# A change to a kernel

A Trainium2 kernel in raw Bass. Each change is traced through the code before it is run; then its result is given, and at the end why.

## The inputs

From the reference program:

~~~python
kernel_name = 'mk_gnn_resnorm_d1_gnn_r8_d41a4d'
_drawn_inputs = setup_inputs
def setup_inputs(seed: int=0):
    np.random.seed(seed)
    _w = jnp.asarray
    def _rec_inputs():
        import jax
        import jax.numpy as jnp
        _gk = jax.random.key(seed)
        x = -0.0001978 + 0.9998 * jax.random.normal(jax.random.fold_in(_gk, 1), (12500, 64), jnp.float32)
        _s = jax.random.randint(jax.random.fold_in(_gk, 2), (100000,), 0, 12500, jnp.int32)
        _d = jax.random.randint(jax.random.fold_in(_gk, 3), (100000,), 0, 12500, jnp.int32)
        _loop = jnp.arange(12500, dtype=jnp.int32)
        src = jnp.concatenate([_s, _d, _loop])
        dst = jnp.concatenate([_d, _s, _loop])
        _o = jnp.argsort(dst, stable=True)
        src = src[_o]
        dst = dst[_o]
        edge_attr_64 = 5.93493e-05 + 1.00006 * jax.random.normal(jax.random.fold_in(_gk, 11), (212500, 64), jnp.float32)
        return (x, src, dst, edge_attr_64)
    x, src, dst, edge_attr_64 = _rec_inputs()
    def _L0_gnn_setup():
        import jax, jax.numpy as jnp
        import numpy as np
        N = 12500
        E = 150000
        D = 64
        def leaky_relu(x, slope=0.2):
            return jnp.where(x >= 0, x, slope * x)
        key = jax.random.key(seed)
        ks = jax.random.split(key, 10)
        indices = jax.random.randint(ks[0], (2, E), 0, N, dtype=jnp.int64)
        features = jax.random.normal(ks[1], (N, D), dtype=jnp.float32)
        e_r = jax.random.normal(ks[2], (E, D), dtype=jnp.float32)
        s = 1.0 / np.sqrt(D)
        W1_w = jax.random.normal(ks[3], (D, D), dtype=jnp.float32) * s
        W1_b = jax.random.normal(ks[4], (D,), dtype=jnp.float32) * s
        W2_w = jax.random.normal(ks[5], (D, D), dtype=jnp.float32) * s
        W2_b = jax.random.normal(ks[6], (D,), dtype=jnp.float32) * s
        Watt_w = jax.random.normal(ks[7], (D, D), dtype=jnp.float32) * s
        Watt_b = jax.random.normal(ks[8], (D,), dtype=jnp.float32) * s
        return {'indices': indices, 'features': features, 'e_r': e_r, 'num_nodes': N, 'W1_w': W1_w, 'W1_b': W1_b, 'W2_w': W2_w, 'W2_b': W2_b, 'Watt_w': Watt_w, 'Watt_b': Watt_b}
    _L0_gnn_all = _L0_gnn_setup()
    _L0_gnn_in = {k: v for k, v in _L0_gnn_all.items() if k in ('W1_w', 'W1_b', 'W2_w', 'W2_b', 'Watt_w', 'Watt_b')}
    del _L0_gnn_all
    return {'x': x, 'src': src, 'dst': dst, 'edge_attr_64': edge_attr_64, 'L0_gnn_W1_w': _L0_gnn_in['W1_w'], 'L0_gnn_W1_b': _L0_gnn_in['W1_b'], 'L0_gnn_W2_w': _L0_gnn_in['W2_w'], 'L0_gnn_W2_b': _L0_gnn_in['W2_b'], 'L0_gnn_Watt_w': _L0_gnn_in['Watt_w'], 'L0_gnn_Watt_b': _L0_gnn_in['Watt_b']}
def setup_inputs(seed=0):
    import zlib
    import numpy as np
    out = dict(_drawn_inputs(seed))
    spreads = {}
    factors = {'L0_gnn_Watt_b': 4.767}
    for name, (base, spread) in spreads.items():
        noise = np.random.default_rng([zlib.crc32(name.encode()), seed]).standard_normal(out[name].shape)
        drawn = base * np.exp(spread * noise) if base else spread * noise
        out[name] = jnp.asarray(drawn.astype(out[name].dtype))
    for name, factor in factors.items():
        out[name] = (out[name] * factor).astype(out[name].dtype)
    return out
~~~

## The kernel

This version passes the check below. Parts that the changes do not touch are left out, as marked.

~~~python
from contextlib import ExitStack
import concourse.bass as bass
from concourse import mybir
ALU = mybir.AluOpType
ACT = mybir.ActivationFunctionType
AX = mybir.AxisListType
F32 = mybir.dt.float32
BF16 = mybir.dt.bfloat16
I32 = mybir.dt.int32
P = 128
MAIN = 16
TAIL = 3
TILES = MAIN + TAIL
CHUNK = 4
SEARCH_ROW = 1700
STEP = 7
MASKED = float(2 ** 100)
LOWEST = -3.0e38
SLOPE = 0.2
EPS_ALPHA = 1e-9
EPS_NORM = 1e-5
def gnn_layer(nc, x, src, dst, edge_attr, w1, b1, w2, b2, watt, batt, out):
    N, D = x.shape
    E, = src.shape
    BLOCKS = (N + P - 1) // P
    LAST_NODES = N - (BLOCKS - 1) * P
    WINDOW = TILES * P
    ROWS = E // SEARCH_ROW
    STEPS = BLOCKS // STEP
    CHUNKS = [range(a, min(a + CHUNK, TILES)) for a in range(0, TILES, CHUNK)]
    NC = len(CHUNKS)
    LOADS = 6
    assert D == 64 and ROWS * SEARCH_ROW == E and STEPS * STEP == BLOCKS
    assert BLOCKS % 2 == 0 and BLOCKS + 1 <= P and ROWS <= P and E >= WINDOW
    with ExitStack() as ctx:
        def sb(name, shape, dt=F32):
            return ctx.enter_context(nc.sbuf_tensor(name, shape, dt))
        def bank(name, dt=F32):
            return ctx.enter_context(nc.psum_tensor(name, [P, 512 * 4 // mybir.dt.size(dt)], dt))
        def sem(name):
            return ctx.enter_context(nc.semaphore(name))
        table = nc.dram_tensor("table", (N, 2 * D), F32, kind="Internal").ap()
        ident = sb("ident", [P, P])
        ident16 = sb("ident16", [P, P], BF16)
        iota_f = sb("iota_f", [P, P])
        iota_i = sb("iota_i", [P, P], I32)
        sel = sb("sel", [3 * TILES, TILES, P], BF16)
# ... lines 48 to 60 left out
        negbig = sb("negbig", [P, 1])
# ... lines 62 to 83 left out
        got = [sb(f"got{q}", [P, TILES, 2 * D]) for q in range(2)]
        base = sb("base", [P, 1])
        dst_rel = [sb(f"dst_rel{q}", [P, TILES]) for q in range(2)]
        hot = [sb(f"hot{q}", [P, TILES, P]) for q in range(2)]
        hotT = [sb(f"hotT{q}", [P, TILES, P], BF16) for q in range(2)]
        mask = [sb(f"mask{q}", [P, TILES, P], BF16) for q in range(2)]
        raw = [sb(f"raw{q}", [P, TILES]) for q in range(2)]
        scaled = sb("scaled", [P, TILES])
        score = sb("score", [P, TILES])
        score3 = sb("score3", [P, TILES, 3], BF16)
        rest1 = sb("rest1", [P, TILES])
        rest2 = sb("rest2", [P, TILES])
        score3T = sb("score3T", [3 * TILES, P], BF16)
# ... lines 97 to 101 left out
        edge_max = sb("edge_max", [P, TILES])
        below_max = sb("below_max", [P, TILES])
        arg = sb("arg", [P, TILES])
        weighted = sb("weighted", [P, TILES, D + 1])
        den = sb("den", [P, 1])
        rden = sb("rden", [P, 1])
# ... lines 108 to 110 left out
        z1 = sb("z1", [P, D])
        z2 = sb("z2", [P, D])
# ... lines 113 to 119 left out
        ps_hotT = [bank(f"ps_hotT{i}") for i in range(2)]
        ps_sc = [bank(f"ps_sc{i}") for i in range(2)]
        ps_acc = bank("ps_acc")
        ps_misc = bank("ps_misc")
        m_sT = ps_misc[:, 0:64]
# ... lines 125 to 131 left out
        pool_c = sem("pool_c")
# ... lines 133 to 150 left out
        hot_built = sem("hot_built")
        hotT_ps = sem("hotT_ps")
        hotT_sb = sem("hotT_sb")
# ... lines 154 to 158 left out
        split_done = sem("split_done")
        sT_ps = sem("sT_ps")
        sT_sb = sem("sT_sb")
        sc_ready = sem("sc_ready")
# ... lines 163 to 165 left out
        arg_done = sem("arg_done")
        exp_done = sem("exp_done")
        weights_done = sem("weights_done")
        summed = sem("summed")
# ... lines 170 to 179 left out
        own = {name: sem(f"dve_{name}") for name in
               ("rel", "base", "scaled", "score", "s0", "r1", "s1", "r2", "nmax", "m0", "q1", "m1", "q2",
                "emax", "bmax", "den", "rden", "z1", "z2", "y", "bn", "aggr")}
        block = ctx.enter_context(nc.Block())
        def pipeline(e, step):
            step(0, 0)
            step(1, 1)
            with e.Fori(1, BLOCKS // 2 - 1) as pair:
                for q in range(2):
                    step(pair * 2 + q, q)
            step(BLOCKS - 2, 0)
            step(BLOCKS - 1, 1)
        def known(b):
            return isinstance(b, int)
        def half(b, q):
            return b // 2 if known(b) else (b - q) // 2
# ... lines 196 to 244 left out
        def _(pool):
            pool.memset(x_sb[:, BLOCKS - 1, :], 0.0).then_inc(pool_c, 1)
            pool.dma_start(table[:, D:2 * D], x).then_inc(x_copied, 16)
            pool.memset(ident[:, :], 0.0).then_inc(pool_c, 1)
            pool.wait_ge(pool_c, 2)
            pool.affine_select(out=ident[:, :], in_=ident[:, :], compare_op=ALU.not_equal, fill=1.0,
                               base=0, pattern=[[-1, P]], channel_multiplier=1).then_inc(pool_c, 1)
            pool.iota(iota_i[:, :], pattern=[[1, P]], base=0, channel_multiplier=0).then_inc(pool_c, 1)
            pool.iota(bound_i[:, :], pattern=[[0, 1]], base=0, channel_multiplier=P).then_inc(pool_c, 1)
            pool.iota(bound_row_i[:, :], pattern=[[P, P]], base=0, channel_multiplier=0).then_inc(pool_c, 1)
            pool.memset(sel[:, :, :], 1.0).then_inc(pool_c, 1)
            pool.wait_ge(pool_c, 7)
            pool.affine_select(out=sel[:, :, :], in_=sel[:, :, :], compare_op=ALU.is_ge, fill=0.0,
                               base=0, pattern=[[-3, TILES], [0, P]], channel_multiplier=1).then_inc(pool_c, 1)
            pool.wait_ge(pool_c, 8)
            pool.affine_select(out=sel[:, :, :], in_=sel[:, :, :], compare_op=ALU.is_ge, fill=0.0,
                               base=2, pattern=[[3, TILES], [0, P]], channel_multiplier=-1).then_inc(pool_c, 1)
            for q in range(2):
                pool.memset(got[q][:, MAIN:TILES, :], 0.0).then_inc(pool_c, 1)
            pool.wait_ge(pool_c, 11)
            pool.wait_ge(row_ready, 1)
            pool.indirect_dma_start(rows_i[0:BLOCKS + 1, :], None, dst.rearrange("(r c) -> r c", r=ROWS),
                                    bass.IndirectOffsetOnAxis(ap=row_idx[0:BLOCKS + 1, :], axis=0),
                                    bounds_check=ROWS - 1, oob_is_err=True).then_inc(rows_got, 16)
            pool.wait_ge(windows_ready, 1)
            pool.wait_ge(x_copied, 16)
            pool.wait_ge(h_out, 16 * (STEPS + 1))
            def gather(b, q):
                pool.wait_ge(loaded[q], (half(b, q) + 1) * (16 * LOADS))
                if not known(b) or b >= 2:
                    pool.wait_ge(weights_done, (b - 1) * NC)
                n = pool.value_load(count_i[0:1, bass.ds(b, 1)] if not known(b) else count_i[0:1, b:b + 1],
                                    min_val=0, max_val=E)
                for c, tiles in enumerate(CHUNKS):
                    for g in tiles:
                        def one():
                            pool.indirect_dma_start(got[q][:, g, :], None, table,
                                                    bass.IndirectOffsetOnAxis(ap=src_i[q][:, g:g + 1], axis=0),
                                                    bounds_check=N - 1, oob_is_err=True)\
                                .then_inc(gathered[q][c], 16)
# ... lines 285 to 290 left out
                                pool.inc_swdge_sem([gathered[q][c]], [16], mode="add")
            pipeline(pool, gather)
        @block.scalar
        def _(act):
# ... lines 295 to 297 left out
            act.wait_ge(first_ps, 1)
            act.activation(first_row[0:1, :], ps_acc[0:1, 128:256], ACT.Copy).then_inc(first_ready, 1)
            with act.Fori(0, STEPS) as s:
                act.wait_ge(xT_ps, s + 1)
                act.activation(xT[:, 0:4, :], ps_hd[0][0:D, :].rearrange("p (b n) -> p b n", n=P), ACT.Copy)
                act.activation(xT[:, 4:STEP, :],
                               ps_hd[1][0:D, 0:(STEP - 4) * P].rearrange("p (b n) -> p b n", n=P),
                               ACT.Copy).then_inc(xT_sb, 1)
            def copy_hot(b, q):
                for c, tiles in enumerate(CHUNKS):
                    act.wait_ge(hotT_ps, b * NC + (c + 1))
                    a, z = tiles[0], tiles[-1] + 1
                    ps = ps_hotT[(q + c) % 2][:, 0:(z - a) * P].rearrange("p (g e) -> p g e", e=P)
                    act.activation(hotT[q][:, a:z, :], ps, ACT.Copy)
                    act.activation(mask[q][:, a:z, :], ps, ACT.Identity, bias=negbig[:, 0:1],
                                   scale=MASKED).then_inc(hotT_sb, 1)
            def tanh(b, q, c):
                a, z = CHUNKS[c][0], CHUNKS[c][-1] + 1
                act.wait_ge(added, b * NC + (c + 1))
                act.activation(edge[q][:, a:z, :], edge[q][:, a:z, :], ACT.Tanh).then_inc(tanh_done, 1)
            def weigh(b, q):
                act.wait_ge(arg_done, b + 1)
                if not known(b) or b >= 1:
                    act.wait_ge(summed, b)
                act.activation(weighted[:, :, D], arg[:, :], ACT.Exp).then_inc(exp_done, 1)
                act.wait_ge(exp_done, b + 1)
                for c, tiles in enumerate(CHUNKS):
                    for g in tiles:
                        last = act.activation(weighted[:, g, 0:D], got[q][:, g, D:2 * D], ACT.Copy,
                                              scale=weighted[:, g, D:D + 1])
                    last.then_inc(weights_done, 1)
            def finish(b):
                act.wait_ge(spT_ps, b + 1)
                act.activation(sum_prodT[:, :], m_spT, ACT.Copy).then_inc(spT_sb, 1)
            def behind(b, q, part):
                if part == 0:
                    act.wait_ge(sT_ps, b + 1)
                    act.activation(score3T[:, :], m_sT.bitcast(BF16)[0:3 * TILES, :], ACT.Copy).then_inc(sT_sb, 1)
                elif part == 1:
                    weigh(b, q)
                else:
                    finish(b)
            copy_hot(0, 0)
            def step(b, q):
                lag = not known(b) or b >= 1
                if lag:
                    behind(b - 1, 1 - q, 0)
                tanh(b, q, 0)
                tanh(b, q, 1)
                tanh(b, q, 2)
                if lag:
                    behind(b - 1, 1 - q, 1)
                tanh(b, q, 3)
                if not known(b) or b + 1 < BLOCKS:
                    copy_hot(b + 1, 1 - q)
                tanh(b, q, 4)
                if lag:
                    behind(b - 1, 1 - q, 2)
            pipeline(act, step)
            for part in range(3):
                behind(BLOCKS - 1, 1, part)
            act.wait_ge(y_done, BLOCKS)
            act.activation(std[:, :], stats[:, :, 1], ACT.Sqrt, bias=eps_col[:, 0:1]).then_inc(std_ready, 1)
        @block.tensor
        def _(pe):
            pe.wait_ge(pool_c, 3)
            pe.wait_ge(w_in, 16 * 6)
            pe.transpose(ps_misc[0:D, 0:D], watt_sb[:, :], ident[0:D, 0:D])
# ... lines 366 to 381 left out
            def project(s):
# ... lines 383 to 385 left out
                for k in range(STEP):
                    last = pe.matmul(ps_sc[1][:, k * D:(k + 1) * D], xT[:, k, :], wattT[:, :],
                                     start=True, stop=True)
                last.then_inc(h_ps, 1)
            for s in range(STEPS):
                transpose_x(s)
                project(s)
            def transpose_hot(b, q):
                for c, tiles in enumerate(CHUNKS):
                    pe.wait_ge(hot_built, b * NC + (c + 1))
                    if not known(b) or b * NC + c >= 2:
                        pe.wait_ge(hotT_sb, b * NC + (c - 1))
                    for k, g in enumerate(tiles):
                        last = pe.transpose(ps_hotT[(q + c) % 2][:, k * P:(k + 1) * P], hot[q][:, g, :], ident[:, :])
                    last.then_inc(hotT_ps, 1)
            def expand(b, q, c):
                if c == 0:
                    pe.wait_ge(hotT_sb, (b + 1) * NC)
                if not known(b) or b * NC + c >= 2:
                    pe.wait_ge(hd_used, b * NC + (c - 1))
                for k, g in enumerate(CHUNKS[c]):
                    for part in range(3):
                        rhs = h3[:, b, part, :] if known(b) else \
                            h3[:, bass.ds(b, 1), part, :].rearrange("p a d -> p (a d)")
                        last = pe.matmul(ps_hd[(q + c) % 2][:, k * D:(k + 1) * D], hotT[q][:, g, :], rhs,
                                         start=(part == 0), stop=(part == 2))
                last.then_inc(hd_ready, 1)
            def transpose_scores(b):
                pe.wait_ge(pool_c, 11)
                pe.wait_ge(split_done, b + 1)
                pe.transpose(m_sT.bitcast(BF16)[0:3 * TILES, :], score3[:, :, :].rearrange("p g s -> p (g s)"),
                             ident16[:, :]).then_inc(sT_ps, 1)
            def spread_scores(b, q):
                pe.wait_ge(sT_sb, b + 1)
                for c, tiles in enumerate(CHUNKS):
                    if not known(b) or b * NC + c >= 2:
                        pe.wait_ge(sc_used, b * NC + (c - 1))
                    for k, g in enumerate(tiles):
                        last = pe.matmul(ps_sc[(q + c) % 2][:, k * P:(k + 1) * P], sel[:, g, :], score3T[:, :],
                                         start=True, stop=True)
                    last.then_inc(sc_ready, 1)
            def spread_max(b, q):
                pe.wait_ge(max_split, b + 1)
                for g in range(TILES):
                    last = pe.matmul(m_max[:, 3 * g:3 * g + 3], hotT[q][:, g, :], max3[:, :],
                                     start=True, stop=True)
                last.then_inc(max_ps, 1)
            def sum_edges(b, q):
                if not known(b) or b >= 1:
                    pe.wait_ge(h_neigh_done, b)
                for c, tiles in enumerate(CHUNKS):
                    pe.wait_ge(weights_done, b * NC + (c + 1))
                    for g in tiles:
                        last = pe.matmul(ps_acc[:, 0:D + 1], hot[q][:, g, :], weighted[:, g, :],
                                         start=(g == 0), stop=(g == TILES - 1))
                last.then_inc(summed, 1)
            def finish(b):
                pe.wait_ge(sp_done, b + 1)
                pe.transpose(m_spT, sum_prod[:, :], ident[:, :]).then_inc(spT_ps, 1)
                pe.wait_ge(spT_sb, b + 1)
                pe.matmul(m_out, sum_prodT[:, :], w12T[:, :], start=True, stop=True).then_inc(out_ps, 1)
            pe.wait_ge(h3_ready, 1)
            transpose_hot(0, 0)
            def step(b, q):
                lag = not known(b) or b >= 1
                expand(b, q, 0)
                if lag:
                    transpose_scores(b - 1)
                    spread_scores(b - 1, 1 - q)
                expand(b, q, 1)
                if lag:
                    spread_max(b - 1, 1 - q)
                expand(b, q, 2)
                expand(b, q, 3)
                if lag:
                    sum_edges(b - 1, 1 - q)
                if not known(b) or b + 1 < BLOCKS:
                    transpose_hot(b + 1, 1 - q)
                expand(b, q, 4)
                if lag:
                    finish(b - 1)
            pipeline(pe, step)
# ... lines 468 to 471 left out
            sum_edges(b, 1)
            finish(b)
        @block.vector
        def _(dve):
            done = [0]
            def link(ins):
                done[0] += 1
                ins.then_inc(dve_c, 1)
                dve.wait_ge(dve_c, done[0])
            dve.memset(ones[:, :], 1.0)
            dve.memset(negbig[:, :], -MASKED)
# ... lines 483 to 485 left out
            dve.wait_ge(pool_c, 11)
            dve.tensor_copy(ident16[:, :], ident[:, :])
            dve.tensor_copy(iota_f[:, :], iota_i[:, :])
# ... lines 489 to 524 left out
            dve.wait_ge(h3_ready, 1)
            def chain(name, ins, count):
                ins.then_inc(own[name], 1)
                dve.wait_ge(own[name], count + 1)
            def build_hot(b, q):
                dve.wait_ge(loaded[q], (half(b, q) + 1) * (16 * LOADS))
                if not known(b) or b >= 2:
                    dve.wait_ge(summed, b - 1)
                chain("rel", dve.tensor_scalar(dst_rel[q][:, :], dst_i[q][:, :], base[:, 0:1], None,
                                               ALU.subtract), b)
                chain("base", dve.tensor_scalar(base[:, :], base[:, :], float(P), None, ALU.add), b)
                for c, tiles in enumerate(CHUNKS):
                    for g in tiles:
                        last = dve.tensor_scalar(hot[q][:, g, :], iota_f[:, :], dst_rel[q][:, g:g + 1], None,
                                                 ALU.is_equal)
                    last.then_inc(hot_built, 1)
            def add(b, q, c):
                a, z = CHUNKS[c][0], CHUNKS[c][-1] + 1
                dve.wait_ge(gathered[q][c], (half(b, q) + 1) * (16 * (z - a)))
                dve.tensor_tensor(edge[q][:, a:z, :], edge[q][:, a:z, :], got[q][:, a:z, 0:D],
                                  ALU.add).then_inc(added, 1)
            def dot(b, q, c):
                a, z = CHUNKS[c][0], CHUNKS[c][-1] + 1
                dve.wait_ge(tanh_done, b * NC + (c + 1))
                dve.wait_ge(hd_ready, b * NC + (c + 1))
                ps = ps_hd[(q + c) % 2][:, 0:(z - a) * D].rearrange("p (g d) -> p g d", d=D)
                dve.tensor_tensor(edge[q][:, a:z, :], edge[q][:, a:z, :], ps, ALU.mult).then_inc(hd_used, 1)
                dve.wait_ge(hd_used, b * NC + (c + 1))
                dve.tensor_reduce(raw[q][:, a:z], edge[q][:, a:z, :], AX.X, ALU.add).then_inc(scored, 1)
            def split_scores(b, q):
                dve.wait_ge(scored, (b + 1) * NC)
                chain("scaled", dve.tensor_scalar(scaled[:, :], raw[q][:, :], D ** -0.5, None, ALU.mult), b)
                chain("score", dve.scalar_tensor_tensor(out=score[:, :], in0=scaled[:, :], scalar=SLOPE,
                                                        in1=scaled[:, :], op0=ALU.mult, op1=ALU.max), b)
                chain("s0", dve.tensor_copy(score3[:, :, 0], score[:, :]), b)
                chain("r1", dve.tensor_tensor(rest1[:, :], score[:, :], score3[:, :, 0], ALU.subtract), b)
                chain("s1", dve.tensor_copy(score3[:, :, 1], rest1[:, :]), b)
                chain("r2", dve.tensor_tensor(rest2[:, :], rest1[:, :], score3[:, :, 1], ALU.subtract), b)
                dve.tensor_copy(score3[:, :, 2], rest2[:, :]).then_inc(split_done, 1)
            def take_max(b, q):
                for c, tiles in enumerate(CHUNKS):
                    n = len(tiles) * P
                    dve.wait_ge(pool_c, 11)
                    dve.wait_ge(sc_ready, b * NC + (c + 1))
                    m = mask[q][:, tiles[0]:tiles[-1] + 1, :].rearrange("p g e -> p (g e)")
                    dve.tensor_tensor_reduce(
                        out=m, in0=ps_sc[(q + c) % 2][:, 0:n], in1=m,
                        scale=1.0, scalar=LOWEST, op0=ALU.add, op1=ALU.max,
                        accum_out=chunk_max[:, c:c + 1]).then_inc(sc_used, 1)
                dve.wait_ge(sc_used, (b + 1) * NC)
                chain("nmax", dve.tensor_reduce(node_max[:, :], chunk_max[:, :], AX.X, ALU.max), b)
                chain("m0", dve.tensor_copy(max3[:, 0:1], node_max[:, :]), b)
                chain("q1", dve.tensor_tensor(mrest1[:, :], node_max[:, :], max3[:, 0:1], ALU.subtract), b)
                chain("m1", dve.tensor_copy(max3[:, 1:2], mrest1[:, :]), b)
                chain("q2", dve.tensor_tensor(mrest2[:, :], mrest1[:, :], max3[:, 1:2], ALU.subtract), b)
                dve.tensor_copy(max3[:, 2:3], mrest2[:, :]).then_inc(max_split, 1)
            def exponents(b):
                dve.wait_ge(max_ps, b + 1)
                chain("emax", dve.tensor_reduce(edge_max[:, :], m_max.rearrange("p (g s) -> p g s", s=3),
                                                AX.X, ALU.add), b)
                chain("bmax", dve.tensor_tensor(below_max[:, :], score[:, :], edge_max[:, :], ALU.subtract), b)
                dve.tensor_scalar(arg[:, :], below_max[:, :], 0.0, None, ALU.min).then_inc(arg_done, 1)
            def at(t, b):
                return t[:, b, :] if known(b) else t[:, bass.ds(b, 1), :].rearrange("p a d -> p (a d)")
            def neighbours(b):
                dve.wait_ge(summed, b + 1)
                chain("den", dve.tensor_scalar(den[:, :], ps_acc[:, D:D + 1], EPS_ALPHA, None, ALU.add), b)
                chain("rden", dve.reciprocal(rden[:, :], den[:, :]), b)
                dve.tensor_scalar(h_neigh[:, :], ps_acc[:, 0:D], rden[:, 0:1], None, ALU.mult)\
                    .then_inc(h_neigh_done, 1)
                dve.wait_ge(h_neigh_done, b + 1)
                dve.tensor_tensor(sum_prod[:, 0:D], h_neigh[:, :], at(x_sb, b), ALU.add)
                dve.tensor_tensor(sum_prod[:, D:2 * D], h_neigh[:, :], at(x_sb, b), ALU.mult).then_inc(sp_done, 1)
            def residual(b):
                dve.wait_ge(out_ps, b + 1)
                chain("z1", dve.tensor_tensor(z1[:, :], m_out, b12[:, :], ALU.add), b)
                chain("z2", dve.scalar_tensor_tensor(out=z2[:, :], in0=z1[:, :], scalar=SLOPE, in1=z1[:, :],
                                                     op0=ALU.mult, op1=ALU.max), b)
                chain("y", dve.tensor_tensor(y_new[:, :], at(x_sb, b), z2[:, :], ALU.add), b)
                dve.tensor_copy(at(y_sb, b), y_new[:, :])
                dve.bn_stats(bn6[:, :], y_new[:, :]).then_inc(own["bn"], 1)
                dve.wait_ge(pool_c, 11)
                dve.wait_ge(own["bn"], b + 1)
                chain("aggr", dve.bn_aggr(mean_var[:, :], bn6[:, :]), b)
                dve.tensor_copy(at(stats, b), mean_var[:, :]).then_inc(y_done, 1)
            build_hot(0, 0)
            def step(b, q):
                lag = not known(b) or b >= 1
                add(b, q, 0)
                if lag:
                    split_scores(b - 1, 1 - q)
                add(b, q, 1)
                dot(b, q, 0)
                if lag:
                    take_max(b - 1, 1 - q)
                add(b, q, 2)
                dot(b, q, 1)
                if lag:
                    exponents(b - 1)
                add(b, q, 3)
                dot(b, q, 2)
                if not known(b) or b + 1 < BLOCKS:
                    build_hot(b + 1, 1 - q)
                dot(b, q, 3)
                if lag:
                    neighbours(b - 1)
                add(b, q, 4)
                dot(b, q, 4)
                if lag:
                    residual(b - 1)
            pipeline(dve, step)
            b = BLOCKS - 1
            split_scores(b, 1)
# ... lines 638 to 648 left out
_INS = ['x', 'src', 'dst', 'edge_attr_64', 'L0_gnn_W1_w', 'L0_gnn_W1_b', 'L0_gnn_W2_w', 'L0_gnn_W2_b',
        'L0_gnn_Watt_w', 'L0_gnn_Watt_b']
def kernel(**inputs):
# ... lines 652 to 656 left out
    for name in _INS:
        a = _np.ascontiguousarray(inputs[name])
        arrays[f"in_{name}"] = a
        args.append(nc.dram_tensor(f"in_{name}", a.shape, mybir.dt.from_np(a.dtype), kind="ExternalInput").ap())
    args.append(nc.dram_tensor("out_0", arrays["in_x"].shape, F32, kind="ExternalOutput").ap())
# ... lines 662 to 665 left out
~~~

## The check

Each version is built for the chip and then run in the instruction-level simulator with its race detector on. The run must end, and the outputs must be finite and agree with the reference within bounds. A version can fail by a data race, a semaphore race, a deadlock, NaN or inf, wrong values, a read of memory that it has not written, or a refusal by the build. The simulator fills memory that was never written with NaN and refuses most reads of bytes that still belong to an earlier tile.

## Change 1, to the kernel above

~~~diff
--- before.py
+++ after.py
@@ -42,9 +42,9 @@
         table = nc.dram_tensor("table", (N, 2 * D), F32, kind="Internal").ap()
         ident = sb("ident", [P, P])
         ident16 = sb("ident16", [P, P], BF16)
-        iota_f = sb("iota_f", [P, P])
+        iota_h = sb("iota_h", [P, P], BF16)
         iota_i = sb("iota_i", [P, P], I32)
-        sel = sb("sel", [3 * TILES, TILES, P], BF16)
+        sel = sb("sel", [TILES, TILES, P])
         x_sb = sb("x_sb", [P, BLOCKS, D])
         y_sb = sb("y_sb", [P, BLOCKS, D])
         h3 = sb("h3", [P, BLOCKS, 3, D], BF16)
@@ -58,7 +58,6 @@
         b1_bc = sb("b1_bc", [P, D])
         b2_bc = sb("b2_bc", [P, D])
         b12 = sb("b12", [P, D])
-        negbig = sb("negbig", [P, 1])
         eps_col = sb("eps_col", [P, 1])
         ones = sb("ones", [P, 1])
         rows_i = sb("rows_i", [P, SEARCH_ROW], I32)
@@ -81,28 +80,24 @@
         src_i = [sb(f"src_i{q}", [P, TILES], I32) for q in range(2)]
         dst_i = [sb(f"dst_i{q}", [P, TILES], I32) for q in range(2)]
         edge = [sb(f"edge{q}", [P, TILES, D]) for q in range(2)]
-        got = [sb(f"got{q}", [P, TILES, 2 * D]) for q in range(2)]
+        got = [sb(f"got{q}", [P, TILES, 2 * D + 1]) for q in range(2)]
         base = sb("base", [P, 1])
         dst_rel = [sb(f"dst_rel{q}", [P, TILES]) for q in range(2)]
-        hot = [sb(f"hot{q}", [P, TILES, P]) for q in range(2)]
+        mask = [sb(f"mask{q}", [P, TILES, P], BF16) for q in range(2)]
+        maskT = [sb(f"maskT{q}", [P, TILES, P], BF16) for q in range(2)]
         hotT = [sb(f"hotT{q}", [P, TILES, P], BF16) for q in range(2)]
-        mask = [sb(f"mask{q}", [P, TILES, P], BF16) for q in range(2)]
         raw = [sb(f"raw{q}", [P, TILES]) for q in range(2)]
         scaled = sb("scaled", [P, TILES])
         score = sb("score", [P, TILES])
-        score3 = sb("score3", [P, TILES, 3], BF16)
-        rest1 = sb("rest1", [P, TILES])
-        rest2 = sb("rest2", [P, TILES])
-        score3T = sb("score3T", [3 * TILES, P], BF16)
+        scoreT = sb("scoreT", [TILES, P])
         chunk_max = sb("chunk_max", [P, NC])
         node_max = sb("node_max", [P, 1])
         max3 = sb("max3", [P, 3], BF16)
         mrest1 = sb("mrest1", [P, 1])
         mrest2 = sb("mrest2", [P, 1])
         edge_max = sb("edge_max", [P, TILES])
-        below_max = sb("below_max", [P, TILES])
         arg = sb("arg", [P, TILES])
-        weighted = sb("weighted", [P, TILES, D + 1])
+        weight = sb("weight", [P, TILES, P])
         den = sb("den", [P, 1])
         rden = sb("rden", [P, 1])
         h_neigh = sb("h_neigh", [P, D])
@@ -117,11 +112,11 @@
         rstd = sb("rstd", [P, BLOCKS])
         xT = sb("xT", [D, STEP, P])
         ps_hd = [bank(f"ps_hd{i}") for i in range(2)]
-        ps_hotT = [bank(f"ps_hotT{i}") for i in range(2)]
+        ps_maskT = [bank(f"ps_maskT{i}", BF16) for i in range(2)]
         ps_sc = [bank(f"ps_sc{i}") for i in range(2)]
         ps_acc = bank("ps_acc")
         ps_misc = bank("ps_misc")
-        m_sT = ps_misc[:, 0:64]
+        m_sT = ps_misc[0:TILES, 384:384 + P]
         m_max = ps_misc[:, 64:64 + 3 * TILES]
         m_spT = ps_misc[:, 128:256]
         m_out = ps_misc[:, 256:256 + D]
@@ -148,15 +143,15 @@
         h3_ready = sem("h3_ready")
         loaded = [sem(f"loaded{q}") for q in range(2)]
         gathered = [[sem(f"gathered{q}_{c}") for c in range(NC)] for q in range(2)]
-        hot_built = sem("hot_built")
-        hotT_ps = sem("hotT_ps")
-        hotT_sb = sem("hotT_sb")
+        mask_built = sem("mask_built")
+        maskT_ps = sem("maskT_ps")
+        maskT_sb = sem("maskT_sb")
         hd_ready = sem("hd_ready")
         hd_used = sem("hd_used")
         added = sem("added")
         tanh_done = sem("tanh_done")
         scored = sem("scored")
-        split_done = sem("split_done")
+        score_done = sem("score_done")
         sT_ps = sem("sT_ps")
         sT_sb = sem("sT_sb")
         sc_ready = sem("sc_ready")
@@ -164,7 +159,6 @@
         max_split = sem("max_split")
         max_ps = sem("max_ps")
         arg_done = sem("arg_done")
-        exp_done = sem("exp_done")
         weights_done = sem("weights_done")
         summed = sem("summed")
         h_neigh_done = sem("h_neigh_done")
@@ -178,8 +172,8 @@
         normed = sem("normed")
         stored = sem("stored")
         own = {name: sem(f"dve_{name}") for name in
-               ("rel", "base", "scaled", "score", "s0", "r1", "s1", "r2", "nmax", "m0", "q1", "m1", "q2",
-                "emax", "bmax", "den", "rden", "z1", "z2", "y", "bn", "aggr")}
+               ("rel", "base", "scaled", "nmax", "m0", "q1", "m1", "q2",
+                "emax", "den", "rden", "z1", "z2", "y", "bn", "aggr")}
         block = ctx.enter_context(nc.Block())
         def pipeline(e, step):
             step(0, 0)
@@ -252,16 +246,13 @@
             pool.iota(iota_i[:, :], pattern=[[1, P]], base=0, channel_multiplier=0).then_inc(pool_c, 1)
             pool.iota(bound_i[:, :], pattern=[[0, 1]], base=0, channel_multiplier=P).then_inc(pool_c, 1)
             pool.iota(bound_row_i[:, :], pattern=[[P, P]], base=0, channel_multiplier=0).then_inc(pool_c, 1)
-            pool.memset(sel[:, :, :], 1.0).then_inc(pool_c, 1)
+            pool.memset(sel[:, :, :], 0.0).then_inc(pool_c, 1)
             pool.wait_ge(pool_c, 7)
-            pool.affine_select(out=sel[:, :, :], in_=sel[:, :, :], compare_op=ALU.is_ge, fill=0.0,
-                               base=0, pattern=[[-3, TILES], [0, P]], channel_multiplier=1).then_inc(pool_c, 1)
-            pool.wait_ge(pool_c, 8)
-            pool.affine_select(out=sel[:, :, :], in_=sel[:, :, :], compare_op=ALU.is_ge, fill=0.0,
-                               base=2, pattern=[[3, TILES], [0, P]], channel_multiplier=-1).then_inc(pool_c, 1)
+            pool.affine_select(out=sel[:, :, :], in_=sel[:, :, :], compare_op=ALU.not_equal, fill=1.0,
+                               base=0, pattern=[[-1, TILES], [0, P]], channel_multiplier=1).then_inc(pool_c, 1)
             for q in range(2):
-                pool.memset(got[q][:, MAIN:TILES, :], 0.0).then_inc(pool_c, 1)
-            pool.wait_ge(pool_c, 11)
+                pool.memset(got[q][:, MAIN:TILES, 0:2 * D], 0.0).then_inc(pool_c, 1)
+            pool.wait_ge(pool_c, 10)
             pool.wait_ge(row_ready, 1)
             pool.indirect_dma_start(rows_i[0:BLOCKS + 1, :], None, dst.rearrange("(r c) -> r c", r=ROWS),
                                     bass.IndirectOffsetOnAxis(ap=row_idx[0:BLOCKS + 1, :], axis=0),
@@ -271,14 +262,14 @@
             pool.wait_ge(h_out, 16 * (STEPS + 1))
             def gather(b, q):
                 pool.wait_ge(loaded[q], (half(b, q) + 1) * (16 * LOADS))
-                if not known(b) or b >= 2:
-                    pool.wait_ge(weights_done, (b - 1) * NC)
                 n = pool.value_load(count_i[0:1, bass.ds(b, 1)] if not known(b) else count_i[0:1, b:b + 1],
                                     min_val=0, max_val=E)
                 for c, tiles in enumerate(CHUNKS):
+                    if not known(b) or b >= 2:
+                        pool.wait_ge(summed, (b - 2) * NC + (c + 1))
                     for g in tiles:
                         def one():
-                            pool.indirect_dma_start(got[q][:, g, :], None, table,
+                            pool.indirect_dma_start(got[q][:, g, 0:2 * D], None, table,
                                                     bass.IndirectOffsetOnAxis(ap=src_i[q][:, g:g + 1], axis=0),
                                                     bounds_check=N - 1, oob_is_err=True)\
                                 .then_inc(gathered[q][c], 16)
@@ -303,59 +294,59 @@
                 act.activation(xT[:, 4:STEP, :],
                                ps_hd[1][0:D, 0:(STEP - 4) * P].rearrange("p (b n) -> p b n", n=P),
                                ACT.Copy).then_inc(xT_sb, 1)
-            def copy_hot(b, q):
+            def copy_mask(b, q):
                 for c, tiles in enumerate(CHUNKS):
-                    act.wait_ge(hotT_ps, b * NC + (c + 1))
+                    act.wait_ge(maskT_ps, b * NC + (c + 1))
                     a, z = tiles[0], tiles[-1] + 1
-                    ps = ps_hotT[(q + c) % 2][:, 0:(z - a) * P].rearrange("p (g e) -> p g e", e=P)
-                    act.activation(hotT[q][:, a:z, :], ps, ACT.Copy)
-                    act.activation(mask[q][:, a:z, :], ps, ACT.Identity, bias=negbig[:, 0:1],
-                                   scale=MASKED).then_inc(hotT_sb, 1)
+                    ps = ps_maskT[(q + c) % 2][:, 0:(z - a) * P].rearrange("p (g e) -> p g e", e=P)
+                    act.activation(maskT[q][:, a:z, :], ps, ACT.Copy)
+                    act.activation(hotT[q][:, a:z, :], ps, ACT.Copy, bias=1.0,
+                                   scale=1.0 / MASKED).then_inc(maskT_sb, 1)
             def tanh(b, q, c):
                 a, z = CHUNKS[c][0], CHUNKS[c][-1] + 1
                 act.wait_ge(added, b * NC + (c + 1))
                 act.activation(edge[q][:, a:z, :], edge[q][:, a:z, :], ACT.Tanh).then_inc(tanh_done, 1)
-            def weigh(b, q):
-                act.wait_ge(arg_done, b + 1)
+            def weigh(b, q, c):
+                if c == 0:
+                    act.wait_ge(arg_done, b + 1)
                 if not known(b) or b >= 1:
-                    act.wait_ge(summed, b)
-                act.activation(weighted[:, :, D], arg[:, :], ACT.Exp).then_inc(exp_done, 1)
-                act.wait_ge(exp_done, b + 1)
-                for c, tiles in enumerate(CHUNKS):
-                    for g in tiles:
-                        last = act.activation(weighted[:, g, 0:D], got[q][:, g, D:2 * D], ACT.Copy,
-                                              scale=weighted[:, g, D:D + 1])
-                    last.then_inc(weights_done, 1)
+                    act.wait_ge(summed, (b - 1) * NC + (c + 1))
+                for g in CHUNKS[c]:
+                    last = act.activation(weight[:, g, :], mask[q][:, g, :], ACT.Exp, bias=arg[:, g:g + 1])
+                last.then_inc(weights_done, 1)
+            def copy_scores(b):
+                act.wait_ge(sT_ps, b + 1)
+                act.activation(scoreT[:, :], m_sT, ACT.Copy).then_inc(sT_sb, 1)
             def finish(b):
                 act.wait_ge(spT_ps, b + 1)
                 act.activation(sum_prodT[:, :], m_spT, ACT.Copy).then_inc(spT_sb, 1)
-            def behind(b, q, part):
-                if part == 0:
-                    act.wait_ge(sT_ps, b + 1)
-                    act.activation(score3T[:, :], m_sT.bitcast(BF16)[0:3 * TILES, :], ACT.Copy).then_inc(sT_sb, 1)
-                elif part == 1:
-                    weigh(b, q)
-                else:
-                    finish(b)
-            copy_hot(0, 0)
+            copy_mask(0, 0)
             def step(b, q):
                 lag = not known(b) or b >= 1
                 if lag:
-                    behind(b - 1, 1 - q, 0)
+                    copy_scores(b - 1)
                 tanh(b, q, 0)
+                if lag:
+                    weigh(b - 1, 1 - q, 0)
+                    weigh(b - 1, 1 - q, 1)
                 tanh(b, q, 1)
+                if lag:
+                    weigh(b - 1, 1 - q, 2)
+                    weigh(b - 1, 1 - q, 3)
                 tanh(b, q, 2)
                 if lag:
-                    behind(b - 1, 1 - q, 1)
+                    weigh(b - 1, 1 - q, 4)
                 tanh(b, q, 3)
                 if not known(b) or b + 1 < BLOCKS:
-                    copy_hot(b + 1, 1 - q)
+                    copy_mask(b + 1, 1 - q)
+                if lag:
+                    finish(b - 1)
                 tanh(b, q, 4)
-                if lag:
-                    behind(b - 1, 1 - q, 2)
             pipeline(act, step)
-            for part in range(3):
-                behind(BLOCKS - 1, 1, part)
+            copy_scores(BLOCKS - 1)
+            for c in range(NC):
+                weigh(BLOCKS - 1, 1, c)
+            finish(BLOCKS - 1)
             act.wait_ge(y_done, BLOCKS)
             act.activation(std[:, :], stats[:, :, 1], ACT.Sqrt, bias=eps_col[:, 0:1]).then_inc(std_ready, 1)
         @block.tensor
@@ -390,17 +381,18 @@
             for s in range(STEPS):
                 transpose_x(s)
                 project(s)
-            def transpose_hot(b, q):
+            def transpose_mask(b, q):
                 for c, tiles in enumerate(CHUNKS):
-                    pe.wait_ge(hot_built, b * NC + (c + 1))
+                    pe.wait_ge(mask_built, b * NC + (c + 1))
                     if not known(b) or b * NC + c >= 2:
-                        pe.wait_ge(hotT_sb, b * NC + (c - 1))
+                        pe.wait_ge(maskT_sb, b * NC + (c - 1))
                     for k, g in enumerate(tiles):
-                        last = pe.transpose(ps_hotT[(q + c) % 2][:, k * P:(k + 1) * P], hot[q][:, g, :], ident[:, :])
-                    last.then_inc(hotT_ps, 1)
+                        last = pe.transpose(ps_maskT[(q + c) % 2][:, k * P:(k + 1) * P], mask[q][:, g, :],
+                                            ident16[:, :])
+                    last.then_inc(maskT_ps, 1)
             def expand(b, q, c):
                 if c == 0:
-                    pe.wait_ge(hotT_sb, (b + 1) * NC)
+                    pe.wait_ge(maskT_sb, (b + 1) * NC)
                 if not known(b) or b * NC + c >= 2:
                     pe.wait_ge(hd_used, b * NC + (c - 1))
                 for k, g in enumerate(CHUNKS[c]):
@@ -411,17 +403,16 @@
                                          start=(part == 0), stop=(part == 2))
                 last.then_inc(hd_ready, 1)
             def transpose_scores(b):
-                pe.wait_ge(pool_c, 11)
-                pe.wait_ge(split_done, b + 1)
-                pe.transpose(m_sT.bitcast(BF16)[0:3 * TILES, :], score3[:, :, :].rearrange("p g s -> p (g s)"),
-                             ident16[:, :]).then_inc(sT_ps, 1)
+                pe.wait_ge(pool_c, 10)
+                pe.wait_ge(score_done, b + 1)
+                pe.transpose(m_sT, score[:, :], ident[:, :]).then_inc(sT_ps, 1)
             def spread_scores(b, q):
                 pe.wait_ge(sT_sb, b + 1)
                 for c, tiles in enumerate(CHUNKS):
                     if not known(b) or b * NC + c >= 2:
                         pe.wait_ge(sc_used, b * NC + (c - 1))
                     for k, g in enumerate(tiles):
-                        last = pe.matmul(ps_sc[(q + c) % 2][:, k * P:(k + 1) * P], sel[:, g, :], score3T[:, :],
+                        last = pe.matmul(ps_sc[(q + c) % 2][:, k * P:(k + 1) * P], sel[:, g, :], scoreT[:, :],
                                          start=True, stop=True)
                     last.then_inc(sc_ready, 1)
             def spread_max(b, q):
@@ -430,46 +421,51 @@
                     last = pe.matmul(m_max[:, 3 * g:3 * g + 3], hotT[q][:, g, :], max3[:, :],
                                      start=True, stop=True)
                 last.then_inc(max_ps, 1)
-            def sum_edges(b, q):
-                if not known(b) or b >= 1:
+            def sum_edges(b, q, c):
+                if c == 0 and (not known(b) or b >= 1):
                     pe.wait_ge(h_neigh_done, b)
-                for c, tiles in enumerate(CHUNKS):
-                    pe.wait_ge(weights_done, b * NC + (c + 1))
-                    for g in tiles:
-                        last = pe.matmul(ps_acc[:, 0:D + 1], hot[q][:, g, :], weighted[:, g, :],
-                                         start=(g == 0), stop=(g == TILES - 1))
+                pe.wait_ge(weights_done, b * NC + (c + 1))
+                for g in CHUNKS[c]:
+                    last = pe.matmul(ps_acc[:, 0:D + 1], weight[:, g, :], got[q][:, g, D:2 * D + 1],
+                                     start=(g == 0), stop=(g == TILES - 1))
                 last.then_inc(summed, 1)
             def finish(b):
                 pe.wait_ge(sp_done, b + 1)
                 pe.transpose(m_spT, sum_prod[:, :], ident[:, :]).then_inc(spT_ps, 1)
                 pe.wait_ge(spT_sb, b + 1)
                 pe.matmul(m_out, sum_prodT[:, :], w12T[:, :], start=True, stop=True).then_inc(out_ps, 1)
+            transpose_mask(0, 0)
             pe.wait_ge(h3_ready, 1)
-            transpose_hot(0, 0)
             def step(b, q):
                 lag = not known(b) or b >= 1
                 expand(b, q, 0)
                 if lag:
                     transpose_scores(b - 1)
                     spread_scores(b - 1, 1 - q)
+                    spread_max(b - 1, 1 - q)
                 expand(b, q, 1)
                 if lag:
-                    spread_max(b - 1, 1 - q)
+                    sum_edges(b - 1, 1 - q, 0)
+                    sum_edges(b - 1, 1 - q, 1)
                 expand(b, q, 2)
+                if lag:
+                    sum_edges(b - 1, 1 - q, 2)
+                    sum_edges(b - 1, 1 - q, 3)
                 expand(b, q, 3)
                 if lag:
-                    sum_edges(b - 1, 1 - q)
+                    sum_edges(b - 1, 1 - q, 4)
                 if not known(b) or b + 1 < BLOCKS:
-                    transpose_hot(b + 1, 1 - q)
+                    transpose_mask(b + 1, 1 - q)
+                if lag:
+                    finish(b - 1)
                 expand(b, q, 4)
-                if lag:
-                    finish(b - 1)
             pipeline(pe, step)
             b = BLOCKS - 1
             transpose_scores(b)
             spread_scores(b, 1)
             spread_max(b, 1)
-            sum_edges(b, 1)
+            for c in range(NC):
+                sum_edges(b, 1, c)
             finish(b)
         @block.vector
         def _(dve):
@@ -479,13 +475,14 @@
                 ins.then_inc(dve_c, 1)
                 dve.wait_ge(dve_c, done[0])
             dve.memset(ones[:, :], 1.0)
-            dve.memset(negbig[:, :], -MASKED)
+            dve.memset(got[0][:, :, 2 * D:2 * D + 1], 1.0)
+            dve.memset(got[1][:, :, 2 * D:2 * D + 1], 1.0)
             dve.memset(eps_col[:, :], EPS_NORM)
             dve.memset(first[:, :], 0.0)
             link(dve.memset(base[:, :], 0.0))
-            dve.wait_ge(pool_c, 11)
+            dve.wait_ge(pool_c, 10)
             dve.tensor_copy(ident16[:, :], ident[:, :])
-            dve.tensor_copy(iota_f[:, :], iota_i[:, :])
+            dve.tensor_copy(iota_h[:, :], iota_i[:, :])
             dve.tensor_copy(bound[:, :], bound_i[:, :])
             link(dve.tensor_copy(bound_row[:, :], bound_row_i[:, :]))
             dve.wait_ge(rows_in, 16)
@@ -526,18 +523,18 @@
             def chain(name, ins, count):
                 ins.then_inc(own[name], 1)
                 dve.wait_ge(own[name], count + 1)
-            def build_hot(b, q):
+            def build_mask(b, q):
                 dve.wait_ge(loaded[q], (half(b, q) + 1) * (16 * LOADS))
                 if not known(b) or b >= 2:
-                    dve.wait_ge(summed, b - 1)
+                    dve.wait_ge(weights_done, (b - 1) * NC)
                 chain("rel", dve.tensor_scalar(dst_rel[q][:, :], dst_i[q][:, :], base[:, 0:1], None,
                                                ALU.subtract), b)
                 chain("base", dve.tensor_scalar(base[:, :], base[:, :], float(P), None, ALU.add), b)
                 for c, tiles in enumerate(CHUNKS):
                     for g in tiles:
-                        last = dve.tensor_scalar(hot[q][:, g, :], iota_f[:, :], dst_rel[q][:, g:g + 1], None,
-                                                 ALU.is_equal)
-                    last.then_inc(hot_built, 1)
+                        last = dve.tensor_scalar(mask[q][:, g, :], iota_h[:, :], dst_rel[q][:, g:g + 1],
+                                                 -MASKED, ALU.not_equal, ALU.mult)
+                    last.then_inc(mask_built, 1)
             def add(b, q, c):
                 a, z = CHUNKS[c][0], CHUNKS[c][-1] + 1
                 dve.wait_ge(gathered[q][c], (half(b, q) + 1) * (16 * (z - a)))
@@ -551,22 +548,20 @@
                 dve.tensor_tensor(edge[q][:, a:z, :], edge[q][:, a:z, :], ps, ALU.mult).then_inc(hd_used, 1)
                 dve.wait_ge(hd_used, b * NC + (c + 1))
                 dve.tensor_reduce(raw[q][:, a:z], edge[q][:, a:z, :], AX.X, ALU.add).then_inc(scored, 1)
-            def split_scores(b, q):
+            def scale_scores(b, q):
                 dve.wait_ge(scored, (b + 1) * NC)
                 chain("scaled", dve.tensor_scalar(scaled[:, :], raw[q][:, :], D ** -0.5, None, ALU.mult), b)
-                chain("score", dve.scalar_tensor_tensor(out=score[:, :], in0=scaled[:, :], scalar=SLOPE,
-                                                        in1=scaled[:, :], op0=ALU.mult, op1=ALU.max), b)
-                chain("s0", dve.tensor_copy(score3[:, :, 0], score[:, :]), b)
-                chain("r1", dve.tensor_tensor(rest1[:, :], score[:, :], score3[:, :, 0], ALU.subtract), b)
-                chain("s1", dve.tensor_copy(score3[:, :, 1], rest1[:, :]), b)
-                chain("r2", dve.tensor_tensor(rest2[:, :], rest1[:, :], score3[:, :, 1], ALU.subtract), b)
-                dve.tensor_copy(score3[:, :, 2], rest2[:, :]).then_inc(split_done, 1)
+                dve.scalar_tensor_tensor(out=score[:, :], in0=scaled[:, :], scalar=SLOPE,
+                                         in1=scaled[:, :], op0=ALU.mult, op1=ALU.max).then_inc(score_done, 1)
             def take_max(b, q):
                 for c, tiles in enumerate(CHUNKS):
                     n = len(tiles) * P
-                    dve.wait_ge(pool_c, 11)
-                    dve.wait_ge(sc_ready, b * NC + (c + 1))
-                    m = mask[q][:, tiles[0]:tiles[-1] + 1, :].rearrange("p g e -> p (g e)")
+                    spread = b * NC + (c + 1)
+                    if not known(b):
+                        spread = dve.snap(spread)
+                    dve.wait_ge(pool_c, 10)
+                    dve.wait_ge(sc_ready, spread)
+                    m = maskT[q][:, tiles[0]:tiles[-1] + 1, :].rearrange("p g e -> p (g e)")
                     dve.tensor_tensor_reduce(
                         out=m, in0=ps_sc[(q + c) % 2][:, 0:n], in1=m,
                         scale=1.0, scalar=LOWEST, op0=ALU.add, op1=ALU.max,
@@ -582,12 +577,11 @@
                 dve.wait_ge(max_ps, b + 1)
                 chain("emax", dve.tensor_reduce(edge_max[:, :], m_max.rearrange("p (g s) -> p g s", s=3),
                                                 AX.X, ALU.add), b)
-                chain("bmax", dve.tensor_tensor(below_max[:, :], score[:, :], edge_max[:, :], ALU.subtract), b)
-                dve.tensor_scalar(arg[:, :], below_max[:, :], 0.0, None, ALU.min).then_inc(arg_done, 1)
+                dve.tensor_tensor(arg[:, :], score[:, :], edge_max[:, :], ALU.subtract).then_inc(arg_done, 1)
             def at(t, b):
                 return t[:, b, :] if known(b) else t[:, bass.ds(b, 1), :].rearrange("p a d -> p (a d)")
             def neighbours(b):
-                dve.wait_ge(summed, b + 1)
+                dve.wait_ge(summed, (b + 1) * NC)
                 chain("den", dve.tensor_scalar(den[:, :], ps_acc[:, D:D + 1], EPS_ALPHA, None, ALU.add), b)
                 chain("rden", dve.reciprocal(rden[:, :], den[:, :]), b)
                 dve.tensor_scalar(h_neigh[:, :], ps_acc[:, 0:D], rden[:, 0:1], None, ALU.mult)\
@@ -603,38 +597,35 @@
                 chain("y", dve.tensor_tensor(y_new[:, :], at(x_sb, b), z2[:, :], ALU.add), b)
                 dve.tensor_copy(at(y_sb, b), y_new[:, :])
                 dve.bn_stats(bn6[:, :], y_new[:, :]).then_inc(own["bn"], 1)
-                dve.wait_ge(pool_c, 11)
+                dve.wait_ge(pool_c, 10)
                 dve.wait_ge(own["bn"], b + 1)
                 chain("aggr", dve.bn_aggr(mean_var[:, :], bn6[:, :]), b)
                 dve.tensor_copy(at(stats, b), mean_var[:, :]).then_inc(y_done, 1)
-            build_hot(0, 0)
+            build_mask(0, 0)
             def step(b, q):
                 lag = not known(b) or b >= 1
+                if lag:
+                    scale_scores(b - 1, 1 - q)
                 add(b, q, 0)
                 if lag:
-                    split_scores(b - 1, 1 - q)
-                add(b, q, 1)
+                    take_max(b - 1, 1 - q)
                 dot(b, q, 0)
                 if lag:
-                    take_max(b - 1, 1 - q)
-                add(b, q, 2)
-                dot(b, q, 1)
-                if lag:
                     exponents(b - 1)
-                add(b, q, 3)
-                dot(b, q, 2)
+                for c in (1, 2, 3):
+                    add(b, q, c)
+                    dot(b, q, c)
                 if not known(b) or b + 1 < BLOCKS:
-                    build_hot(b + 1, 1 - q)
-                dot(b, q, 3)
+                    build_mask(b + 1, 1 - q)
                 if lag:
                     neighbours(b - 1)
                 add(b, q, 4)
+                if lag:
+                    residual(b - 1)
                 dot(b, q, 4)
-                if lag:
-                    residual(b - 1)
             pipeline(dve, step)
             b = BLOCKS - 1
-            split_scores(b, 1)
+            scale_scores(b, 1)
             take_max(b, 1)
             exponents(b)
             neighbours(b)
~~~

### Trace

1. The diff in order.
 - Declarations: `iota_h` bf16; `sel` fp32 `[19,19,128]`; `negbig` removed; `got` gains column 128; `hot` replaced by `mask` as the edge-major array, with `maskT` as its transpose; one fp32 `score`/`scoreT`; `weight` `[P,19,128]`.
 - PSUM: `ps_maskT` bf16; `m_sT` at `ps_misc[0:19, 384:512]`.
 - Semaphores: renames; `exp_done` and some `own` names removed.
 - Pool: one affine_select on `sel`, `pool_c` total 10, gather waits on `summed` per chunk.
 - ACT: `copy_mask`, `weigh` per chunk, `copy_scores`, new step order.
 - PE: bf16 mask transpose, fp32 score transpose, `sum_edges` per chunk, new step order, first transpose ahead of the `h3_ready` wait.
 - DVE: ones column, `build_mask`, `scale_scores`, snapped wait, `arg` without min, new order.

2. Space. `sel` +4864, `got` +152, `hot` −19456, `maskT` +9728, `weight` over `weighted` +4788, iota −256, and the small ones about −90. The net is about −270 bytes per partition. PSUM has 2+2+2+1+1 = 8 banks, and `bank(..., BF16)` is 1024 elements, 2 KiB. It fits.

3. Pool counts. x_sb 1, ident 2, affine 3, iotas 4, 5, 6, sel memset 7, affine 8, got memsets 9 and 10. The waits on 10 are reachable and cover all. Does `sel` come out right? The expression is p − g; where it is not zero the 0.0 stays, and at p = g the fill is 1.0. So `sel[p,g,:]` selects row g of `scoreT`. An omitted line waiting for 11 would hang, but those lines are unseen and unchanged.

4. Mask values. `ALU.not_equal, ALU.mult` with −2^100 gives −0 for a match and −2^100 otherwise, exact in bf16; 0..127 is exact in `iota_h`. The transpose takes bf16 in, `ident16` and bf16 out, matching the Trainium skill's rule in "PSUM — Partial Sum Buffer" that transposes write the input dtype; every run is 128 long and aligned, so pairs land properly. `hotT` = ps·2^-100 + 1 gives 0 or 1. The float bias on `ACT.Copy` is an immediate. `ident16` is written by DVE before `mask_built`, which PE waits for.

5. Weights. `weight[e,g,n] = exp(mask + arg[e,g])`: 0 for a mismatch, exp(score − max) for a match. Can the missing min produce inf? An edge outside the block has `edge_max` 0 and finite `arg`, but every mask entry is −2^100, so the exponential is 0. For a matching edge the score is at most its node's max up to rounding. The matmul contracts over edges: `weight[:, g, :]` fp32 against `got[..., D:2D+1]` fp32, 65 columns. Column 64 of the result sums the weights through the ones column, which is the denominator `neighbours` reads. Values agree.

6. Ones column. DVE memsets `got[q][:, :, 128:129]`. Pool memsets only `0:2 * D`, and gathers write `0:2 * D`, so no byte is shared. PE reads it after `weights_done`, which follows `arg_done` from DVE. Unconditional gathers or the tail memsets cover the other columns.

7. Gather reuse. At b=2, c=0 Pool waits `summed >= 1`; c=4 waits 5; at b=3, c=0 waits 6. Each value is the finish of `sum_edges(b-2, c)`. Is the DVE read of `got` 0:D also finished? `summed` follows `weights_done`, then `arg_done`, then `scale_scores(b-2)`, which waited for every scored chunk. The increments on `gathered[q][c]` are thereby behind DVE's earlier wait as well. The tail's conditional is partly left out; its printed wait stands before the tile loop.

8. `mask` reuse. `build_mask(2)` waits `weights_done >= 5`, block 0's exponentials; `build_mask(3)` waits 10, block 1's. PE's transpose read of the same buffer precedes `maskT_ps`, the ACT copy and the exponentials.

9. `weight` and `arg`. `weigh(b,c)` waits `summed >= (b-1)*5+c+1`; for b=1, c=0 that is 1, c=4 is 5, the chunk's own last reader. `exponents(b)` overwrites `arg` after `neighbours(b-1)` waited `summed >= b*5`, so all reads by the exponentials are over.

10. `maskT` and `hotT`. `copy_mask(b+1)` overwrites what `take_max(b-1)` read and wrote. ACT has already waited `arg_done >= b` in `weigh(b-1, ., 0)`, and DVE waited `sc_used` before reaching it. PE reads of `hotT` for b−1 stand before its transposes of b+1. The first read of `maskT` by DVE follows `sc_ready`, behind PE's wait for `maskT_sb`.

11. Same-engine read of `score`. It lost its chain wait. `exponents` waits for `max_ps`, and PE reached that only after `score_done`, so completion is ordered. That matters because DRAIN alone does not make such a read safe, per the Trainium skill's "VectorE: DVE Perf Modes". `scaled` and `edge_max` remain chained.

12. Banks. `ps_misc` holds 64..120, 128..255, 256..319 and 384..511. PE writes `m_sT`, then waits `sT_sb` before touching the bank again; `m_max` is read before `sp_done`; `m_spT` is read by ACT before `m_out` is written; `residual(b-1)` reads before `scale_scores(b)` releases the next transpose. `ps_acc` is reopened only behind `h_neigh_done`, and interleaved `start=True` writes go to other banks. `ps_maskT` parity is (5b+c)%2 with `maskT_sb >= 5b+c-1`, the copy two chunks back.

13. Cycle, a middle step b. DVE scales; PE after `expand 0` transposes; ACT copies; PE spreads while DVE takes max. ACT `tanh 0` needs only `add 0`. `dot 0`, then `exponents` with `spread_max` already issued. ACT exponentials 0 and 1 need `arg_done`; `tanh 1` needs `add 1`; PE sums 0 and 1, `expand 2` needs `dot 0`. `expand 3` needs `dot 1`; sum 4 needs the exponential after `tanh 2`. `build_mask` needs all weights of b−1, available before `copy_mask`. `neighbours` feeds PE `finish`, which follows the mask transposes; ACT `finish` precedes `tanh 4`, so `residual` before `dot 4` is released. No cycle.

14. Ends. The first trip: PE waits `mask_built` before `h3_ready`; DVE builds after its own `h3_ready` wait, and all PE projection is already issued, so nothing printed waits on PE. The last block runs scores, max, five weigh/sum chunks, then `summed >= BLOCKS*5`. The snapped wait is the same value 5b+c+1. The load program is left out and unchanged.

15. Weighing. No printed access lacks an order and the values hold. The riskiest new access is the per-chunk gather into `got`, closed by `pool.wait_ge(summed, (b - 2) * NC + (c + 1))`. Some doubt stays with the unseen load and prelude lines. The forecast is a pass.

Verdict before the run: it passes the check (chance of passing: 83 in 100).

### Result

The version passed the check.

## Why change 1 passed

A near version failed with a data race:

~~~text
RaceCondition: Single-core race (core 0)
WRITE(got0) without proper synchronization with prior op WRITE(got0) which is DVE instruction #2, but this WRITE is only synchronized with DVE instructions through #0.
Prior Instruction I-2645 : DVE Memset out=[dt.float32@got0_set+128:[[2451, 128], [129, 19]]] mode=Const constant=1065353216 
Current Instruction I-317 :  PL Memset out=[dt.float32@got0_set+2064:[[2451, 128], [1, 387]]] mode=Const constant=0  update:S[pool_c]++1
~~~

From that version to this one:

~~~diff
--- before.py
+++ after.py
@@ -252,5 +252,5 @@
                                base=0, pattern=[[-1, TILES], [0, P]], channel_multiplier=1).then_inc(pool_c, 1)
             for q in range(2):
-                pool.memset(got[q][:, MAIN:TILES, :], 0.0).then_inc(pool_c, 1)
+                pool.memset(got[q][:, MAIN:TILES, 0:2 * D], 0.0).then_inc(pool_c, 1)
             pool.wait_ge(pool_c, 10)
             pool.wait_ge(row_ready, 1)
~~~

The easiest place to break was the new ones column, `got[q][:, :, 2 * D:2 * D + 1]`. DVE sets it to 1.0, and `sum_edges` later reads it as the denominator's operand. Pool also clears the tail tiles of the same buffers, and nothing orders that memset against the DVE memset: DVE's first printed wait on `pool_c` comes after its own memsets. What keeps them apart is the slice `0:2 * D` in `pool.memset(got[q][:, MAIN:TILES, 0:2 * D], 0.0)`.

The near version used the whole width. Its message names exactly this pair. The DVE memset starts at +128 with step 129 and count 19, which is column 128 of every tile. The Pool memset starts at +2064 = 16 × 129 and covers 387 = 3 × 129 elements, so it includes column 128 of tiles 16, 17 and 18. Had the zero landed last, those tiles' weights would be missing from `den` (not run).

The gathers are narrowed to `got[q][:, g, 0:2 * D]` as well, so no later write touches the column. The rule, that two engines may write one buffer unordered only if their bytes are disjoint, is the one the message applies. The Trainium skill's overview page supports it: engines run in parallel and synchronise only through semaphores.

On a chip. No chip run of this version is shown, and a pass in the simulator leaves that open.

The trace in hindsight. The forecast was right. Step 6 decided it: it compared the DVE memset of column 128 with Pool's `0:2 * D` and found no shared byte, which is precisely what the near version lacks. Step 15 named a different access as riskiest, the per-chunk gather closed by `summed`; that argument also holds, since b=2, c=0 waits for 1 and b=3, c=0 for 6. Recounting space gives −270 bytes, as step 2 states. Steps 3, 7 and 14 touched left-out lines: a possible wait for 11, the gather's conditional tail, and the load program. The pass settles the doubt over a hang or race there in the simulator.

To carry over. When a change adds a constant column to a buffer that another engine also clears or fills, compare the column range of every such write with the new column, and look for a wait between them wherever they overlap.
